# Two graph attention layers with residual connections and layer normalization

A Trainium2 kernel in raw Bass, and a series of changes to it. Each change is traced through the code, then its result is given.

The kernel runs two attention layers over a graph in phases, each a block with one instruction stream per engine. In the edge phase the pool engine gathers node rows by indirect DMA, the tensor, vector and scalar engines turn them into weighted messages, and the vector engine adds the sums from PSUM into `s.acc`. `middle_phase` walks groups of `GRP` = 7 node blocks through a software pipeline set up by `group_slots`: it divides the sums, projects, normalizes and prepares the tables of the second layer. `last_phase` divides the second layer's sums, adds the kept rows, normalizes and stores. Semaphores raised by the producing instructions order the engines, and also order dependent instructions of one engine.

## The inputs

The reference program's inputs, by name, type and shape:

~~~text
x: float32 [6250, 96]
src: int32 [106250]
dst: int32 [106250]
edge_attr_96: float32 [106250, 96]
L0_gnn_W: float32 [96, 96]
L0_gnn_att_src: float32 [4, 24]
L0_gnn_att_dst: float32 [4, 24]
L0_gnn_gat_bias: float32 [96]
L0_gnn_proj_W: float32 [96, 96]
L0_gnn_proj_b: float32 [96]
L0_gnn_ln_g: float32 [96]
L0_gnn_ln_b: float32 [96]
L1_gnn_Wq: float32 [96, 96]
L1_gnn_bq: float32 [96]
L1_gnn_Wk: float32 [96, 96]
L1_gnn_bk: float32 [96]
L1_gnn_We: float32 [96, 96]
L1_gnn_be: float32 [96]
L1_gnn_Wv: float32 [96, 96]
L1_gnn_bv: float32 [96]
~~~

## The kernel

This version passes the check below. Parts that the changes do not touch are left out, as marked.

~~~python
from contextlib import ExitStack
import concourse.bass as bass
import numpy as np
from concourse import mybir
class Bag:
    pass
F32 = mybir.dt.float32
BF16 = mybir.dt.bfloat16
I32 = mybir.dt.int32
ALU = mybir.AluOpType
ACT = mybir.ActivationFunctionType
AX_X = mybir.AxisListType.X
RMAX = bass.bass_isa.ReduceOp.max
P = 128
D = 96
H0, D0 = 4, 24
H1, D1 = 8, 12
SLOPE, EPS = 0.2, 1e-5
ROW0 = D + 2 * H0
GAT0 = D + H0
ACC0 = D + H0
ACC1 = D + H1
QUAD = 4
RING = 4
PAR = 2
GRP = 7
SHIFT = 8192.0
BIG = 3e38
SPREAD_MAX = 60.0
LAST_DST = 1 << 20
# ... lines 31 to 47 left out
def constants(z):
# ... lines 49 to 51 left out
    cols = [
        np.eye(P, dtype=np.float32),
        np.tile(np.arange(P, dtype=np.float32)[None, :], (P, 1)),
# ... lines 55 to 63 left out
    steps = np.tile(np.arange(z.STEPS, dtype=np.float32)[None, :], (P, 1))
# ... lines 65 to 67 left out
def over(ap, n):
    return ap.unsqueeze(len(ap.shape)).to_broadcast([*ap.shape, n])
def across(ap, n):
    return ap.unsqueeze(1).to_broadcast([ap.shape[0], n, ap.shape[1]])
def held(eng, nobody):
    eng.sem_inc(nobody, 1)
def first_phase(nc, z, d, s):
    with ExitStack() as ctx:
        sb = lambda n, sh, dt=F32: ctx.enter_context(nc.sbuf_tensor(n, sh, dt))
        sem = lambda n: ctx.enter_context(nc.semaphore(n))
# ... lines 78 to 99 left out
        WIN = max(b - a for a, b in windows)
# ... lines 101 to 109 left out
        ps = lambda n: ctx.enter_context(nc.psum_tensor(n, [P, 1024], F32))
# ... lines 111 to 113 left out
        EARLY = z.NG // 2
# ... lines 115 to 140 left out
        N_EDGE = 4 * len(spans) + 3
        banks = [(0, min(512, z.STEPS))] + ([(512, z.STEPS - 512)] if z.STEPS > 512 else [])
        KL = z.T - (z.KC - 1) * P
# ... lines 144 to 157 left out
            def _(sp):
                row = lambda v: v.rearrange("(o e) -> o e", o=1)
                sp.dma_start(w_raw[:, :], d.W).then_inc(w_loaded, 16)
                sp.dma_start(s.cst[:, :], d.cst).then_inc(w_loaded, 16)
                sp.dma_start(att[:, 0:1], d.att_src.rearrange("h (e o) -> (h e) o", o=1)).then_inc(w_loaded, 16)
                sp.dma_start(att[:, 1:2], d.att_dst.rearrange("h (e o) -> (h e) o", o=1)).then_inc(w_loaded, 16)
                for n, (a, b) in enumerate(x_cuts):
                    sp.dma_start(s.x_sb[:, a:b, :],
                                 d.x[a * P:b * P, :].rearrange("(b p) e -> p b e", p=P)).then_inc(x_loaded[n], 16)
                sp.wait_ge(x_cleared, 1)
                if z.REST:
                    sp.dma_start(s.x_sb[0:z.REST, z.FULL, :], d.x[z.FULL * P:z.N, :]).then_inc(x_loaded[-1], 16)
                sp.dma_start(pw_raw[:, :], d.proj_W).then_inc(par_loaded, 16)
                sp.dma_start(gbias[:, :], d.gat_bias.rearrange("(e o) -> e o", o=1)).then_inc(par_loaded, 16)
                sp.dma_start(pbias[:, :], row(d.proj_b)).then_inc(par_loaded, 16)
                sp.dma_start(steps[:, :], d.steps).then_inc(par_loaded, 16)
                for n, (w, b) in enumerate(((d.Wk, d.bk), (d.Wv, d.bv), (d.Wq, d.bq))):
                    sp.dma_start(s.w_kvq[0:D, n * D:(n + 1) * D], w).then_inc(par_more, 16)
                    sp.dma_start(s.w_kvq[D:D + 1, n * D:(n + 1) * D], row(b)).then_inc(par_more, 16)
                sp.dma_start(s.w_e[0:D, :], d.We).then_inc(par_more, 16)
                sp.dma_start(s.w_e[D:D + 1, :], row(d.be)).then_inc(par_more, 16)
                sp.dma_start(s.ln_g[:, :], row(d.ln_g).to_broadcast([P, D])).then_inc(par_more, 16)
                sp.dma_start(s.ln_b[:, :], row(d.ln_b).to_broadcast([P, D])).then_inc(par_more, 16)
                sp.wait_ge(tail_loaded, 16)
                sp.dma_start(dst_i[lp:lp + 1, lk, P - z.TAIL:P],
                             d.dst[z.E - z.TAIL:z.E].rearrange("(o e) -> o e", o=1)).then_inc(edges_loaded, 16)
                with sp.Fori(0, z.NG) as g:
                    for n in range(2):
                        sp.wait_ge(h_copied[n], g + 2)
                    sp.dma_start(t0_rows[:, bass.ds(g * GRP, GRP), :],
                                 s.tab0[:, bass.ds(g * GRP, GRP), 0:GAT0]).then_inc(t0_stored, 16)
                sp.wait_ge(bias_made, 1)
                sp.dma_start(s.w_proj[D:D + 1, :], bias2[:, :]).then_inc(par_more, 16)
                sp.wait_ge(par_more, 16 * 11)
                sp.wait_ge(t0_stored, 16 * z.NG)
# ... lines 193 to 293 left out
            def _(pool):
                pool.memset(dst_i[:, :, :], 0).then_inc(cleared, 1)
                pool.memset(src_i[:, :, :], 0).then_inc(cleared, 1)
                pool.memset(first_i[:, :], 0).then_inc(cleared, 1)
                pool.memset(s.x_sb[:, z.FULL:z.NB, :], 0.0).then_inc(x_cleared, 1)
                def rows(first, last):
                    with pool.Fori(first, last) as g:
                        for n, (a, b) in enumerate(parts):
                            pool.wait_ge(x_turned[n], g + 1)
                            held(pool, nobody)
                            pool.tensor_copy(x_g[:, a:b, :], s.x_sb[:, bass.ds(g * GRP + a, b - a), :]).then_inc(x_copied[n], 1)
                pool.wait_ge(x_loaded[0], 16)
                rows(0, EARLY)
                pool.wait_ge(x_loaded[1], 16 * (1 + bool(z.REST)))
                pool.wait_ge(x_cleared, 1)
                rows(EARLY, z.NG)
                pool.wait_ge(viol_in, 1)
                pool.partition_all_reduce(s.viol[:, :], down_max[:, :], P, RMAX).then_inc(viol_out, 1)
                pool.wait_ge(ext_in, 1)
                pool.partition_all_reduce(ext_all[:, :], ext[:, :], P, RMAX).then_inc(ext_out, 1)
# ... lines 314 to 395 left out
def shift_phase(nc, z, d, s):
    with ExitStack() as ctx:
        sb = lambda n, sh, dt=F32: ctx.enter_context(nc.sbuf_tensor(n, sh, dt))
        sem = lambda n: ctx.enter_context(nc.semaphore(n))
# ... lines 400 to 406 left out
        with nc.Block(no_gpsimd_drain=True) as block:
            @block.scalar
            def _(act):
                act.wait_ge(sc, 7)
                act.activation(s.acc[:, 0:z.NB, D:D + H0], own[:, :, :], ACT.Exp).then_inc(own_exp, 1)
            @block.vector
            def _(dve):
                dve.tensor_copy(ad_c[:, :, 0:H0], a_dst).then_inc(sc, 1)
                dve.tensor_tensor(sum_b[:, :, :], s.bound[:, :, :], a_dst, ALU.add).then_inc(sc, 1)
                dve.tensor_tensor(own[:, :, :], a_src, a_dst, ALU.add).then_inc(sc, 1)
                dve.wait_ge(sc, 2)
                dve.scalar_tensor_tensor(out=ad_c[:, :, H0:2 * H0], in0=sum_b[:, :, :], scalar=SLOPE,
                                         in1=sum_b[:, :, :], op0=ALU.mult, op1=ALU.max).then_inc(sc, 1)
                dve.wait_ge(sc, 3)
                dve.scalar_tensor_tensor(out=part[:, :, 0:H0], in0=own[:, :, :], scalar=SLOPE,
                                         in1=own[:, :, :], op0=ALU.mult, op1=ALU.max).then_inc(sc, 1)
                dve.wait_ge(sc, 5)
                dve.tensor_tensor(own[:, :, :], part[:, :, 0:H0], ad_c[:, :, H0:2 * H0], ALU.subtract).then_inc(sc, 1)
                dve.tensor_copy(s.d_tab[:, 0:z.NB, 0, :], ad_c[:, :, :]).then_inc(sc, 1)
                dve.wait_ge(sc, 7)
                dve.tensor_tensor(rest[:, :, :], ad_c[:, :, :], s.d_tab[:, 0:z.NB, 0, :], ALU.subtract).then_inc(sc, 1)
                dve.wait_ge(sc, 8)
                dve.tensor_copy(s.d_tab[:, 0:z.NB, 1, :], rest[:, :, :]).then_inc(sc, 1)
                dve.wait_ge(sc, 9)
                dve.tensor_tensor(part[:, :, :], rest[:, :, :], s.d_tab[:, 0:z.NB, 1, :], ALU.subtract).then_inc(sc, 1)
                dve.wait_ge(sc, 10)
                dve.tensor_copy(s.d_tab[:, 0:z.NB, 2, :], part[:, :, :]).then_inc(sc, 1)
                dve.wait_ge(own_exp, 1)
                for h in range(H0):
                    dve.tensor_tensor(s.acc[:, 0:z.NB, h * D0:(h + 1) * D0], s.tab0[:, :, h * D0:(h + 1) * D0],
                                      s.acc[:, 0:z.NB, D + h:D + h + 1].to_broadcast([P, z.NB, D0]),
                                      ALU.mult).then_inc(sc, 1)
                dve.wait_ge(sc, 11 + H0)
def exact_max_phase(nc, z, d, s):
    with ExitStack() as ctx:
        sb = lambda n, sh, dt=F32: ctx.enter_context(nc.sbuf_tensor(n, sh, dt))
        sem = lambda n: ctx.enter_context(nc.semaphore(n))
# ... lines 444 to 455 left out
        ps_a = ctx.enter_context(nc.psum_tensor("mx_ps_a", [P, 512], F32))
        ps_d = ctx.enter_context(nc.psum_tensor("mx_ps_d", [P, 512], F32))
# ... lines 458 to 460 left out
        HALF = -(-z.STEPS // 2)
        halves = [(0, HALF), (HALF, z.STEPS - HALF)]
        with nc.Block(no_gpsimd_drain=True) as block:
            @block.gpsimd
            def _(pool):
                wide = pool.value_load(s.is_wide[0:1, 0:1], min_val=0, max_val=1)
                with pool.If(wide != 0):
                    with pool.Fori(0, z.STEPS) as t:
                        pool.wait_ge(idx_set, t + 1)
                        pool.sem_inc(tile_in, 1)
                        pool.indirect_dma_start(rows[:, :], None, d.T0,
                                                bass.IndirectOffsetOnAxis(ap=idx[:, 0:1], axis=0)).then_inc(landed, 16)
                with pool.Else():
                    pool.sem_inc(tile_in, 1)
            @block.tensor
            def _(pe):
                wide = pe.value_load(s.is_wide[0:1, 0:1], min_val=0, max_val=1)
                with pe.If(wide != 0):
                    pe.wait_ge(pos_set, 1)
                    pe.matmul(ps_a[:, 0:HALF], pos_p[:, :], s.block_f[:, 0:HALF], start=True, stop=True)
                    pe.matmul(ps_d[:, 0:z.STEPS - HALF], pos_p[:, :], s.block_f[:, HALF:z.STEPS],
                              start=True, stop=True).then_inc(block_out, 1)
                    with pe.Fori(0, z.STEPS) as t:
                        pe.wait_ge(spread_set, t + 1)
                        for h in range(H0):
                            pe.matmul(ps_a[:, h * P:(h + 1) * P], wide_s[:, h, :], s.ident[:, :], start=True, stop=True)
                        pe.matmul(ps_d[:, 0:P], wide_s[:, H0, :], s.ident[:, :], start=True, stop=True).then_inc(turned, 1)
                with pe.Else():
                    pe.sem_inc(turned, 1)
            @block.vector
            def _(dve):
                wide = dve.value_load(s.is_wide[0:1, 0:1], min_val=0, max_val=1)
                with dve.If(wide != 0):
                    dve.memset(pos_p[:, :], float(P)).then_inc(pos_set, 1)
                    dve.wait_ge(block_out, 1)
                    for (at, w), ps in zip(halves, (ps_a, ps_d)):
                        dve.tensor_tensor(dst_abs[:, at:at + w], s.rel0[:, at:at + w], ps[:, 0:w], ALU.add).then_inc(abs_done, 1)
                    dve.wait_ge(abs_done, 2)
                    dve.tensor_copy(s.bound[:, :, :], s.tab0[:, :, D:D + H0]).then_inc(step, 1)
                    dve.wait_ge(step, 1)
                    PER = 6 + 5 * z.NB
                    with dve.Fori(0, z.STEPS) as t:
                        base = dve.snap(t * PER + 1)
                        dve.tensor_copy(dst_col[:, :], dst_abs[:, bass.ds(t, 1)]).then_inc(step, 1)
                        dve.tensor_copy(idx[:, :], s.src_idx[:, bass.ds(t, 1)]).then_inc(idx_set, 1)
                        dve.wait_ge(landed, t * 16 + 16)
                        for h in range(H0):
                            dve.tensor_scalar(wide_s[:, h, :], rows[:, D + h:D + h + 1].to_broadcast([P, P]), 1.0, None,
                                              ALU.mult).then_inc(step, 1)
                        dve.wait_ge(step, base + 5)
                        dve.tensor_scalar(wide_s[:, H0, :], dst_col[:, 0:1].to_broadcast([P, P]), 1.0, None,
                                          ALU.mult).then_inc(spread_set, 1)
                        dve.wait_ge(turned, t + 1)
                        dve.tensor_copy(a_all[:, :, :].rearrange("p h e -> p (h e)"), ps_a[:, :])
                        dve.tensor_copy(dst_all[:, :], ps_d[:, 0:P]).then_inc(step, 1)
                        with dve.Fori(0, z.NB) as b:
                            at = dve.snap(base + 6 + b * 5)
                            dve.wait_ge(step, at)
                            dve.tensor_copy(nb_col[:, :], s.node_no[:, bass.ds(b, 1)]).then_inc(step, 1)
                            dve.wait_ge(step, at + 1)
                            dve.tensor_scalar(limit[:, :], dst_all[:, :], nb_col[:, 0:1], BIG,
                                              ALU.is_equal, ALU.mult).then_inc(step, 1)
                            dve.wait_ge(step, at + 2)
                            dve.scalar_tensor_tensor(out=cand[:, :, :], in0=across(limit[:, :], H0), scalar=BIG / 2,
                                                     in1=a_all[:, :, :], op0=ALU.subtract, op1=ALU.min).then_inc(step, 1)
                            dve.wait_ge(step, at + 3)
                            dve.tensor_reduce(best[:, :], cand[:, :, :], AX_X, ALU.max).then_inc(step, 1)
                            dve.wait_ge(step, at + 4)
                            dve.tensor_tensor(s.bound[:, bass.ds(b, 1), :].rearrange("p o h -> p (o h)"),
                                              s.bound[:, bass.ds(b, 1), :].rearrange("p o h -> p (o h)"),
                                              best[:, :], ALU.max).then_inc(step, 1)
                        dve.wait_ge(step, base + PER)
                with dve.Else():
                    dve.sem_inc(step, 1)
def edge_phase(nc, z, d, s, layer):
# ... lines 536 to 541 left out
    with ExitStack() as ctx:
        sb = lambda n, sh, dt=F32: ctx.enter_context(nc.sbuf_tensor(f"{n}{layer}", sh, dt))
        ps = lambda n, sh: ctx.enter_context(nc.psum_tensor(f"{n}{layer}", sh, F32))
        sem = lambda n: ctx.enter_context(nc.semaphore(f"{n}{layer}"))
# ... lines 546 to 566 left out
        DST_PAR = 1 if second else PAR
# ... lines 568 to 589 left out
        def in_slots(eng, first, last, slot):
            n_pass = eng.value_load(s.passes[0:1, 0:1], min_val=1, max_val=z.NB)
            with eng.Fori(0, n_pass) as p:
# ... lines 593 to 608 left out
                if eng is nc.vector:
                    dve = eng
                    dve.wait_ge(acc_done, (base + z.NQ + PAR) * QUAD)
                    dve.tensor_scalar(s.rel[:, :], s.rel[:, :], -float(P), None, ALU.add).then_inc(rows_ready, 1)
                    dve.tensor_scalar(s.block_row[:, :], s.block_row[:, :], 1, None, ALU.add).then_inc(rows_ready, 1)
        def steps_of(it, n):
            return bass.ds(it * (RING * QUAD) + n * QUAD, QUAD)
        with nc.Block(no_gpsimd_drain=True) as block:
            @block.gpsimd
            def _(pool):
                def slot(k, base, it, rounds, has):
                    pool.wait_ge(idx_ready, base + (k + 1))
                    pool.wait_ge(msg_done, base + (k + 1))
                    pool.sem_inc(pool_go, 1)
                    for j in range(QUAD):
                        pool.indirect_dma_start(got[:, k % RING, j, :], None, table,
                                                bass.IndirectOffsetOnAxis(ap=idx[:, k % RING, j:j + 1], axis=0)
                                                ).then_inc(gathered[k % RING], 16)
                in_slots(pool, 0, 0, slot)
            @block.sync
            def _(sp):
                if not second:
                    return
                regs = [sp.alloc_register(f"edge_at{j}") for j in range(QUAD)]
                def slot(k, base, it, rounds, has):
                    sp.reg_load(regs, s.edge_row[0:1, steps_of(it, k)])
                    sp.wait_ge(attr_turned, base + (k + 1))
                    for j in range(QUAD):
                        at = sp.snap(regs[j], min_val=0, max_val=z.E - P)
                        sp.dma_start(attr[:, k % RING, j, :], d.attr[bass.ds(at, P), :]).then_inc(attr_in[k % RING], 16)
                in_slots(sp, 0, 0, slot)
            @block.scalar
            def _(act):
                act.sem_inc(hot_t_done, PAR)
                if second:
                    act.sem_inc(attr_t_done, PAR)
                def slot(k, base, it, rounds, has):
                    if has(0):
                        n = k
                        act.wait_ge(score_done, base + (n + 1 + SCORE0))
                        act.wait_ge(sum_done, base + (n - PAR + RING + 1))
                        act.activation(msg[:, n % PAR, :, D:wide], sc_c[:, n % PAR, :, :], ACT.Exp).then_inc(exp_done, 1)
                    if has(2):
                        n = k + 2
                        act.wait_ge(hot_turned, base + (n + 1))
                        act.wait_ge(dst_done, base + (n + 1))
                        act.activation(hot_t[:, n % PAR, :, :], ps_hot[:, n % PAR, :, :], ACT.Copy).then_inc(hot_t_done, 1)
                        if second:
                            act.wait_ge(attr_turned, base + (n + RING + 1))
                            act.wait_ge(e_done, base + (n + 1))
                            act.activation(attr_t[0:D, n % PAR, :, :], ps_attr[0:D, n % PAR, :, :],
                                           ACT.Copy).then_inc(attr_t_done, 1)
                in_slots(act, -2, 0, slot)
            @block.tensor
            def _(pe):
# ... lines 664 to 668 left out
                regs = [pe.alloc_register(f"block_at{layer}_{j}") for j in range(QUAD)]
                def slot(k, base, it, rounds, has):
                    if has(-1):
                        n = k - 1
# ... lines 673 to 711 left out
                in_slots(pe, -2, 1, slot)
            @block.vector
            def _(dve):
                dve.sem_inc(rows_ready, 2)
                dve.sem_inc(msg_done, RING)
                dve.sem_inc(dst_used, DST_PAR)
                dve.sem_inc(acc_done, QUAD * PAR)
                if second:
                    dve.sem_inc(e_used, 1)
                regs = [[dve.alloc_register(f"sum_at{layer}_{n}_{j}") for j in range(QUAD)] for n in range(PAR)]
                def slot(k, base, it, rounds, has):
                    def add(j):
                        if not has(-2):
                            return
                        n = k - 2
                        if j == 0:
                            dve.wait_ge(sum_done, base + (n + RING + 1))
                        b = dve.snap(regs[n % PAR][j], min_val=0, max_val=z.BROWS - 1)
                        to = acc[:, bass.ds(b, 1), 0:wide].rearrange("p o e -> p (o e)")
                        dve.wait_ge(acc_done, (base + (n + PAR)) * QUAD + j)
                        dve.tensor_tensor(to, to, ps_acc[:, n % PAR, j * wide:(j + 1) * wide], ALU.add).then_inc(acc_done, 1)
                    add(0)
                    add(1)
                    if has(-1):
                        n = k - 1
                        dve.wait_ge(exp_done, base + (n + 1))
                        val = got[:, n % RING, :, D:2 * D] if second else got[:, n % RING, :, 0:D]
                        dve.tensor_tensor(msg[:, n % PAR, :, 0:D].rearrange("p j (h e) -> p j h e", e=hd),
                                          val.rearrange("p j (h e) -> p j h e", e=hd),
                                          over(msg[:, n % PAR, :, D:wide], hd), ALU.mult).then_inc(msg_done, 1)
                    if has(3):
                        n = k + 3
                        dve.tensor_copy(idx[:, n % RING, :], s.src_idx[:, steps_of(it, n)]).then_inc(idx_ready, 1)
                    if has(0):
                        dve.wait_ge(gathered[k % RING], (rounds + (k // RING + 1)) * (16 * QUAD))
# ... lines 747 to 750 left out
                        if second:
                            dve.tensor_tensor(prod[:, par, :, :], rows[:, :, 0:D], at, ALU.mult).then_inc(dst_used, 1)
                        else:
                            dve.tensor_tensor(sc_a[:, par, :, :], rows[:, :, D:D + H0], at[:, :, 0:H0], ALU.add).then_inc(mid_a, 1)
                    add(2)
                    if has(0):
                        if second:
                            dve.wait_ge(e_done, base + (k + PAR + 1))
                            dve.wait_ge(dst_used, base + (k + 2))
                            dve.tensor_tensor(prod_e[:, par, :, :], prod[:, par, :, :],
                                              ps_e[:, 0:QUAD * D].rearrange("p (j e) -> p j e", j=QUAD),
                                              ALU.mult).then_inc(e_used, 1)
                        else:
                            dve.wait_ge(mid_a, base + (k + 1))
                            dve.scalar_tensor_tensor(out=sc_b[:, par, :, :], in0=sc_a[:, par, :, :], scalar=SLOPE,
                                                     in1=sc_a[:, par, :, :], op0=ALU.mult, op1=ALU.max).then_inc(mid_b, 1)
                    if has(2):
                        n = k + 2
                        dve.wait_ge(sum_done, base + (n + 1))
                        dve.tensor_tensor(hot[:, n % RING, :, :], across(s.iota[:, :], QUAD),
                                          over(s.rel[:, steps_of(it, n)], P), ALU.is_equal).then_inc(hot_done, 1)
                    if has(-1):
                        dve.reg_load(regs[(k - 1) % PAR], s.block_row[0:1, steps_of(it, k - 1)])
                    if has(0):
                        if second:
                            dve.wait_ge(e_used, base + (k + 2))
                            dve.tensor_reduce(sc_a[:, par, :, :].rearrange("p j h -> p (j h)"),
                                              prod_e[:, par, :, :].rearrange("p j (h e) -> p (j h) e", e=D1),
                                              AX_X, ALU.add).then_inc(mid_a, 1)
                        else:
                            dve.wait_ge(mid_b, base + (k + 1))
                            dve.tensor_tensor(sc_d[:, par, :, :], sc_b[:, par, :, :], at[:, :, H0:2 * H0],
# ... lines 783 to 794 left out
def group_slots(eng, n, first, last, slot):
    for g in range(first, 1):
        slot(g, lambda c, g=g: 0 <= g + c < n)
    with eng.Fori(1, n + first) as g:
        slot(g, lambda c: True)
    for g in range(n + first, n + last):
        slot(g, lambda c, g=g: 0 <= g + c < n)
def statistics(dve, v, stats, mean_var, stats_done, nobody, at, var_out, asked):
    for j in range(GRP):
        ins = dve.bn_stats(stats[:, j, :], v[:, j, :])
    ins.then_inc(stats_done, 1)
    dve.wait_ge(stats_done, at * 2 + 1)
    held(dve, nobody)
    for j in range(GRP):
        ins = dve.bn_aggr(mean_var[:, j, :], stats[:, j, :])
    ins.then_inc(stats_done, 1)
    dve.wait_ge(stats_done, at * 2 + 2)
    dve.tensor_scalar(var_out, mean_var[:, :, 1], EPS, None, ALU.add).then_inc(asked, 1)
def scale_and_bias(dve, mean_var, dev, inv, bias, root, inv_done, scaled, at):
    dve.wait_ge(root, at + 1)
    dve.reciprocal(inv, dev).then_inc(inv_done, 1)
    dve.wait_ge(inv_done, at + 1)
    dve.scalar_tensor_tensor(out=bias, in0=mean_var[:, :, 0], scalar=-1.0, in1=inv,
                             op0=ALU.mult, op1=ALU.mult).then_inc(scaled, 1)
def normalize(act, out, v, inv, bias, done):
    for j in range(GRP):
        ins = act.activation(out[:, j, :], v[:, j, :], ACT.Identity, scale=inv[:, j:j + 1], bias=bias[:, j:j + 1])
    ins.then_inc(done, 1)
def middle_phase(nc, z, d, s):
    with ExitStack() as ctx:
        sb = lambda n, sh, dt=F32: ctx.enter_context(nc.sbuf_tensor(f"mid_{n}", sh, dt))
        sem = lambda n: ctx.enter_context(nc.semaphore(f"mid_{n}"))
        inv = sb("inv", [P, z.NB, H0])
        agg = sb("agg", [P, GRP, D])
        agg_t = sb("agg_t", [D + 1, GRP * P])
        v1 = sb("v1", [P, GRP, D])
        n1g = sb("n1g", [P, GRP, D])
        xb = sb("xb", [P, GRP, D])
        v2 = sb("v2", [P, GRP, D])
        x1g = sb("x1g", [P, GRP, D])
        stats = [sb(f"stats{n}", [P, GRP, 6]) for n in range(2)]
        mean_var = [sb(f"mean_var{n}", [P, GRP, 2]) for n in range(2)]
# ... lines 837 to 843 left out
        ps_t = ctx.enter_context(nc.psum_tensor("mid_ps_t", [P, 1024], F32))
        ps_z = ctx.enter_context(nc.psum_tensor("mid_ps_z", [P, 1024], F32))
        ps_k = ctx.enter_context(nc.psum_tensor("mid_ps_k", [P, 4, 512], F32))
# ... lines 847 to 863 left out
        NG = z.NG
        def blocks(g, a=0, b=GRP):
            return bass.ds(g * GRP + a, b - a)
        with nc.Block(no_gpsimd_drain=True) as block:
            @block.sync
            def _(sp):
                with sp.Fori(0, NG) as g:
                    sp.wait_ge(kv_copied, g * 2 + 2)
                    sp.dma_start(t1_rows[:, blocks(g), :], kv[:, :, :]).then_inc(t1_stored, 16)
                sp.wait_ge(t1_stored, 16 * (NG + 1))
            @block.scalar
            def _(act):
                act.sem_inc(t1_stored, 16)
                act.sem_inc(normed, 1)
                def project(g, n):
                    a, b = parts[n]
                    act.wait_ge(k_done, g * 2 + (n - 1))
                    if n == 0:
                        act.wait_ge(t1_stored, g * 16)
                        act.wait_ge(split_done, g)
                    held(act, nobody)
                    act.activation(kv[:, a:b, :], ps_k[:, 0:b - a, 0:2 * D], ACT.Copy).then_inc(kv_copied, 1)
                    for to in (s.q_tab[:, blocks(g - 1, a, b), 0, :], q[:, a:b, :]):
                        ins = act.activation(to, ps_k[:, 0:b - a, 2 * D:3 * D], ACT.Copy,
                                             scale=1.0 / float(np.sqrt(D1)))
                    ins.then_inc(q_copied, 1)
                def slot(g, has):
                    if has(0):
                        act.wait_ge(scaled, g + 1)
                        act.wait_ge(x1_kept, g + 1)
                        held(act, nobody)
                        normalize(act, x1g, v2, inv_dev[1], bias, normed)
                    if has(1):
                        act.wait_ge(asked[0], g + 2)
                        act.activation(dev[0][:, :], dev[0][:, :], ACT.Sqrt).then_inc(root[0], 1)
                    if has(-1):
                        project(g, 0)
                    if has(2):
                        act.wait_ge(agg_turned, g + 4)
                        act.activation(agg_t[0:D, 0:4 * P], ps_t[0:D, 0:4 * P], ACT.Copy)
                        act.activation(agg_t[0:D, 4 * P:GRP * P], ps_t[0:D, 4 * P:GRP * P], ACT.Copy).then_inc(agg_copied, 1)
                    if has(-1):
                        project(g, 1)
                    if has(0):
                        act.wait_ge(x1_turned, g + 1)
                        act.activation(s.x_t1[0:D, 0, 0:4 * P], ps_t[0:D, 0:4 * P], ACT.Copy)
                        act.activation(s.x_t1[0:D, 0, 4 * P:GRP * P], ps_t[0:D, 4 * P:GRP * P], ACT.Copy).then_inc(x1_copied, 1)
                    if has(1):
                        act.wait_ge(asked[1], g + 2)
                        act.activation(dev[1][:, :], dev[1][:, :], ACT.Sqrt).then_inc(root[1], 1)
                    if has(3):
                        act.wait_ge(agg_done, g + 4)
                        held(act, nobody)
                        act.activation(s.acc[:, blocks(g + 3), :], over(zeros[:, :], ACC1), ACT.Copy).then_inc(cleared, 1)
                group_slots(act, NG, -3, 1, slot)
            @block.tensor
            def _(pe):
                pe.wait_ge(ones_set, 2)
                pe.sem_inc(agg_turned, 1)
                def project(g, n):
                    a, b = parts[n]
                    for j in range(a, b):
                        ins = pe.matmul(ps_k[:, j - a, 0:3 * D], s.x_t1[:, 0, j * P:(j + 1) * P],
                                        s.w_kvq[:, :], start=True, stop=True)
                    ins.then_inc(k_done, 1)
                def slot(g, has):
# ... lines 930 to 932 left out
                    if has(2):
                        pe.wait_ge(agg_done, g + 3)
                        for j in range(GRP):
                            ins = pe.transpose(ps_t[0:D, j * P:(j + 1) * P], agg[:, j, :], s.ident[:, :])
# ... lines 937 to 955 left out
            def _(pool):
                pool.sem_inc(split_done, 1)
                pool.sem_inc(x1_kept, 1)
                def slot(g, has):
                    if has(1):
                        pool.wait_ge(v2_done, g + 2)
                        held(pool, nobody)
                        pool.tensor_tensor(xb[:, :, :], s.x_sb[:, blocks(g + 1), :], across(s.ln_b[:, :], GRP),
                                           ALU.add).then_inc(xb_done, 1)
                    if has(0):
                        pool.wait_ge(normed, g + 2)
                        held(pool, nobody)
                        pool.tensor_copy(s.x1[:, blocks(g), :], x1g[:, :, :]).then_inc(x1_kept, 1)
                    if has(-1):
                        pool.wait_ge(q_copied, g * 2)
                        held(pool, nobody)
                        to = s.q_tab[:, blocks(g - 1), :, :]
                        pool.tensor_tensor(to[:, :, 1, :], q[:, :, :], to[:, :, 0, :], ALU.subtract)
                        pool.tensor_tensor(q_r[:, :, :], q[:, :, :], to[:, :, 0, :], ALU.subtract).then_inc(split_step, 1)
                        pool.wait_ge(split_step, g)
                        held(pool, nobody)
                        pool.tensor_tensor(to[:, :, 2, :], q_r[:, :, :], to[:, :, 1, :], ALU.subtract).then_inc(split_done, 1)
                group_slots(pool, NG, -3, 1, slot)
                pool.wait_ge(split_done, NG + 1)
                pool.wait_ge(x1_kept, NG + 1)
            @block.vector
            def _(dve):
                dve.memset(agg_t[:, :], 1.0).then_inc(ones_set, 1)
                dve.memset(zeros[:, :], 0.0).then_inc(ones_set, 1)
                dve.reciprocal(inv[:, :, :], s.acc[:, 0:z.NB, D:ACC0]).then_inc(inv_set, 1)
                dve.tensor_copy(s.rel[:, :], s.rel0[:, :]).then_inc(ones_set, 1)
                dve.tensor_copy(s.block_row[:, :], s.block_row0[:, :]).then_inc(ones_set, 1)
                dve.sem_inc(v2_done, 1)
                dve.sem_inc(z_read, 1)
                dve.wait_ge(ones_set, 2)
                dve.wait_ge(inv_set, 1)
                def slot(g, has):
                    if has(0):
                        scale_and_bias(dve, mean_var[1], dev[1][:, :], inv_dev[1][:, :], bias[:, :], root[1],
                                       inv_done[1], scaled, g)
                    if has(1):
                        dve.wait_ge(z_done, g + 2)
                        for a, b in parts:
                            ins = dve.tensor_tensor(v1[:, a:b, :], s.x_sb[:, blocks(g + 1, a, b), :],
                                                    ps_z[:, :].rearrange("p (j c) -> p j c", c=P)[:, a:b, 0:D], ALU.add)
                        ins.then_inc(z_read, 1)
                        dve.wait_ge(z_read, g + 3)
                        statistics(dve, v1, stats[0], mean_var[0], stats_done[0], nobody, g + 1, dev[0][:, :], asked[0])
                        for j in range(GRP):
                            ins = dve.scalar_tensor_tensor(out=n1g[:, j, :], in0=v1[:, j, :], scalar=mean_var[0][:, j, 0:1],
                                                           in1=s.ln_g[:, :], op0=ALU.subtract, op1=ALU.mult)
                        ins.then_inc(g_done, 1)
                    if has(1):
                        dve.wait_ge(root[0], g + 2)
                        dve.reciprocal(inv_dev[0][:, :], dev[0][:, :]).then_inc(inv_done[0], 1)
                    if has(3):
                        dve.wait_ge(agg_turned, g + 4)
                        dve.tensor_tensor(agg[:, :, :].rearrange("p j (h e) -> p j h e", e=D0),
                                          s.acc[:, blocks(g + 3), 0:D].rearrange("p j (h e) -> p j h e", e=D0),
                                          over(inv[:, blocks(g + 3), :], D0), ALU.mult).then_inc(agg_done, 1)
                    if has(1):
                        dve.wait_ge(inv_done[0], g + 2)
                        dve.wait_ge(g_done, g + 2)
                        dve.wait_ge(xb_done, g + 2)
                        dve.wait_ge(normed, g + 2)
                        held(dve, nobody)
                        for j in range(GRP):
                            ins = dve.scalar_tensor_tensor(out=v2[:, j, :], in0=n1g[:, j, :], scalar=inv_dev[0][:, j:j + 1],
                                                           in1=xb[:, j, :], op0=ALU.mult, op1=ALU.add)
                        ins.then_inc(v2_done, 1)
                        dve.wait_ge(v2_done, g + 3)
                        statistics(dve, v2, stats[1], mean_var[1], stats_done[1], nobody, g + 1, dev[1][:, :], asked[1])
                group_slots(dve, NG, -3, 0, slot)
                dve.wait_ge(cleared, NG)
def last_phase(nc, z, d, s):
    with ExitStack() as ctx:
        sb = lambda n, sh, dt=F32: ctx.enter_context(nc.sbuf_tensor(f"end_{n}", sh, dt))
        sem = lambda n: ctx.enter_context(nc.semaphore(f"end_{n}"))
        den = sb("den", [P, z.NB, H1])
        inv = sb("inv", [P, z.NB, H1])
        out1 = sb("out1", [P, PAR, GRP, D])
        v = sb("v", [P, PAR, GRP, D])
        stats = sb("stats", [P, GRP, 6])
        mean_var = sb("mean_var", [P, GRP, 2])
        dev = sb("dev", [P, PAR, GRP])
        inv_dev = sb("inv_dev", [P, PAR, GRP])
        bias = sb("bias", [P, PAR, GRP])
        den_done, inv_set, out_done, v_done = sem("den_done"), sem("inv_set"), sem("out_done"), sem("v_done")
        stats_done, asked, root, nobody = sem("stats_done"), sem("asked"), sem("root"), sem("nobody")
        inv_done, scaled, y_done, stored = sem("inv_done"), sem("scaled"), sem("y_done"), sem("stored")
        with nc.Block(no_gpsimd_drain=True) as block:
            @block.gpsimd
            def _(pool):
                for g in range(z.NG):
                    at, par = slice(g * GRP, (g + 1) * GRP), g % PAR
                    pool.wait_ge(inv_set, 1 + (g > 0))
                    pool.tensor_tensor(out1[:, par, :, :].rearrange("p j (h e) -> p j h e", e=D1),
                                       s.acc[:, at, 0:D].rearrange("p j (h e) -> p j h e", e=D1),
                                       over(inv[:, at, :], D1), ALU.mult).then_inc(out_done, 1)
                    pool.wait_ge(out_done, g + 1)
                    if g >= PAR:
                        pool.wait_ge(y_done, g - PAR + 1)
                    pool.tensor_tensor(v[:, par, :, :], s.x1[:, at, :], out1[:, par, :, :], ALU.add).then_inc(v_done, 1)
            @block.scalar
            def _(act):
                for g in range(z.NG):
                    par = g % PAR
                    act.wait_ge(asked, g + 1)
                    act.activation(dev[:, par, :], dev[:, par, :], ACT.Sqrt).then_inc(root, 1)
                    act.wait_ge(scaled, g + 1)
                    normalize(act, s.x_sb[:, g * GRP:(g + 1) * GRP, :], v[:, par, :, :], inv_dev[:, par, :],
                              bias[:, par, :], y_done)
            @block.vector
            def _(dve):
                dve.tensor_scalar(den[:, :, :], s.acc[:, 0:z.NB, D:ACC1], 1e-6, None, ALU.add).then_inc(den_done, 1)
                dve.wait_ge(den_done, 1)
                dve.reciprocal(inv[:, 0:GRP, :], den[:, 0:GRP, :]).then_inc(inv_set, 1)
                dve.reciprocal(inv[:, GRP:, :], den[:, GRP:, :]).then_inc(inv_set, 1)
                for g in range(z.NG):
                    par = g % PAR
                    dve.wait_ge(v_done, g + 1)
                    statistics(dve, v[:, par, :, :], stats, mean_var, stats_done, nobody, g, dev[:, par, :], asked)
                    if g >= PAR:
                        dve.wait_ge(y_done, g - PAR + 1)
                    scale_and_bias(dve, mean_var, dev[:, par, :], inv_dev[:, par, :], bias[:, par, :], root,
                                   inv_done, scaled, g)
            @block.sync
            def _(sp):
                n_stores = 0
                for g in range(z.NG):
                    a, b = g * GRP, min((g + 1) * GRP, z.FULL)
                    sp.wait_ge(y_done, g + 1)
                    if b > a:
                        sp.dma_start(d.out[a * P:b * P, :].rearrange("(b p) e -> p b e", p=P),
                                     s.x_sb[:, a:b, :]).then_inc(stored, 16)
                        n_stores += 1
                    if z.REST and g * GRP <= z.FULL < (g + 1) * GRP:
                        sp.dma_start(d.out[z.FULL * P:z.N, :], s.x_sb[0:z.REST, z.FULL, :]).then_inc(stored, 16)
                        n_stores += 1
                sp.wait_ge(stored, 16 * n_stores)
def build(nc, z, d, where):
    d.T0 = nc.dram_tensor("T0", [z.NB * P, GAT0], F32).ap()
    d.T1 = nc.dram_tensor("T1", [z.NB * P, 2 * D], F32).ap()
    with ExitStack() as ctx:
        def sb(name, shape, dt=F32):
            return ctx.enter_context(nc.sbuf_tensor(name, shape, dt))
# ... lines 1102 to 1127 left out
        with nc.sbuf_tensor("tab0", [P, z.NB, ROW0], F32) as s.tab0, nc.sbuf_tensor("bound", [P, z.NB, H0], F32) as s.bound:
# ... lines 1129 to 1136 left out
_INS = ['x', 'src', 'dst', 'edge_attr_96', 'L0_gnn_W', 'L0_gnn_att_src', 'L0_gnn_att_dst', 'L0_gnn_gat_bias',
        'L0_gnn_proj_W', 'L0_gnn_proj_b', 'L0_gnn_ln_g', 'L0_gnn_ln_b', 'L1_gnn_Wq', 'L1_gnn_bq', 'L1_gnn_Wk',
        'L1_gnn_bk', 'L1_gnn_We', 'L1_gnn_be', 'L1_gnn_Wv', 'L1_gnn_bv']
def program(nc, inputs):
# ... lines 1141 to 1144 left out
    def given(name):
        a = arrays[name]
        return nc.dram_tensor(f"in_{name}_dram", a.shape, mybir.dt.from_np(a.dtype), kind="ExternalInput").ap()
# ... lines 1148 to 1152 left out
    d.out = nc.dram_tensor("out_0_dram", (z.N, D), F32, kind="ExternalOutput").ap()
# ... lines 1154 to 1163 left out
~~~

## The check

Each version is built for the chip and then run in the instruction-level simulator with its race detector on. The run must end, and the outputs must be finite and agree with the reference within bounds. A version can fail by a data race (a PSUM bank conflict among them), a semaphore race, a deadlock, NaN or inf, wrong values, a read of memory that it has not written, or a refusal by the build. The simulator fills memory that was never written with NaN and refuses most reads of bytes that still belong to an earlier tile.

## Change 1, to the kernel above

~~~diff
--- before.py
+++ after.py
@@ -718,15 +718,16 @@
                 dve.sem_inc(acc_done, QUAD * PAR)
                 if second:
                     dve.sem_inc(e_used, 1)
-                regs = [[dve.alloc_register(f"sum_at{layer}_{n}_{j}") for j in range(QUAD)] for n in range(PAR)]
+                regs = [dve.alloc_register(f"sum_at{layer}_{j}") for j in range(QUAD)]
                 def slot(k, base, it, rounds, has):
                     def add(j):
                         if not has(-2):
                             return
                         n = k - 2
                         if j == 0:
+                            dve.reg_load(regs, s.block_row[0:1, steps_of(it, n)])
                             dve.wait_ge(sum_done, base + (n + RING + 1))
-                        b = dve.snap(regs[n % PAR][j], min_val=0, max_val=z.BROWS - 1)
+                        b = dve.snap(regs[j], min_val=0, max_val=z.BROWS - 1)
                         to = acc[:, bass.ds(b, 1), 0:wide].rearrange("p o e -> p (o e)")
                         dve.wait_ge(acc_done, (base + (n + PAR)) * QUAD + j)
                         dve.tensor_tensor(to, to, ps_acc[:, n % PAR, j * wide:(j + 1) * wide], ALU.add).then_inc(acc_done, 1)
@@ -769,8 +770,6 @@
                         dve.wait_ge(sum_done, base + (n + 1))
                         dve.tensor_tensor(hot[:, n % RING, :, :], across(s.iota[:, :], QUAD),
                                           over(s.rel[:, steps_of(it, n)], P), ALU.is_equal).then_inc(hot_done, 1)
-                    if has(-1):
-                        dve.reg_load(regs[(k - 1) % PAR], s.block_row[0:1, steps_of(it, k - 1)])
                     if has(0):
                         if second:
                             dve.wait_ge(e_used, base + (k + 2))
@@ -1046,9 +1045,9 @@
         with nc.Block(no_gpsimd_drain=True) as block:
             @block.gpsimd
             def _(pool):
+                pool.wait_ge(inv_set, 1)
                 for g in range(z.NG):
                     at, par = slice(g * GRP, (g + 1) * GRP), g % PAR
-                    pool.wait_ge(inv_set, 1 + (g > 0))
                     pool.tensor_tensor(out1[:, par, :, :].rearrange("p j (h e) -> p j h e", e=D1),
                                        s.acc[:, at, 0:D].rearrange("p j (h e) -> p j h e", e=D1),
                                        over(inv[:, at, :], D1), ALU.mult).then_inc(out_done, 1)
@@ -1069,8 +1068,7 @@
             def _(dve):
                 dve.tensor_scalar(den[:, :, :], s.acc[:, 0:z.NB, D:ACC1], 1e-6, None, ALU.add).then_inc(den_done, 1)
                 dve.wait_ge(den_done, 1)
-                dve.reciprocal(inv[:, 0:GRP, :], den[:, 0:GRP, :]).then_inc(inv_set, 1)
-                dve.reciprocal(inv[:, GRP:, :], den[:, GRP:, :]).then_inc(inv_set, 1)
+                dve.reciprocal(inv[:, :, :], den[:, :, :]).then_inc(inv_set, 1)
                 for g in range(z.NG):
                     par = g % PAR
                     dve.wait_ge(v_done, g + 1)
~~~

The change gives the vector engine one set of `regs`, loaded from `s.block_row` in `add(0)` instead of a slot earlier, and merges the two reciprocals of `last_phase` under one `inv_set` wait. Two things are to be checked: whether `regs` hold the rows of step `n` at every `add(j)`, and whether `wait_ge(inv_set, 1)` covers every slice of `inv` that the pool engine reads.

`add(j)` sets `n = k - 2` and, for `j == 0`, issues `dve.reg_load(regs, s.block_row[0:1, steps_of(it, n)])`. `steps_of` spans `QUAD` = 4 columns, one per register. `add(0)` is the slot's first printed call, before `add(1)` and `add(2)`, and the next load is in slot `k + 1`. Each `dve.snap(regs[j], ...)` of slot `k` therefore takes the row of step `k - 2`, and one set of registers is enough. `in_slots` rewrites `s.block_row` behind `dve.wait_ge(acc_done, (base + z.NQ + PAR) * QUAD)`, a count that includes every add of the pass, so no load of a pass reads the rows of the next. Each load also comes later in the vector stream than the one it replaces, so it is no closer to the rewrite before its pass.

In `last_phase`, `dve.reciprocal(inv[:, :, :], den[:, :, :]).then_inc(inv_set, 1)` is the only writer of `inv`. It covers all `z.NB` blocks and raises `inv_set` once. The Trainium skill's page "PSUM — Partial Sum Buffer" says that an increment attached to an engine instruction fires on its completion. `pool.wait_ge(inv_set, 1)` stands ahead of the loop, so every `inv[:, at, :]` that the pool engine multiplies by is already written.

Verdict: it passes the check.

Result: the version passed the check.

## Change 2, on top of change 1

~~~diff
--- before.py
+++ after.py
@@ -823,7 +823,7 @@
     with ExitStack() as ctx:
         sb = lambda n, sh, dt=F32: ctx.enter_context(nc.sbuf_tensor(f"mid_{n}", sh, dt))
         sem = lambda n: ctx.enter_context(nc.semaphore(f"mid_{n}"))
-        inv = sb("inv", [P, z.NB, H0])
+        inv = sb("inv", [P, GRP, H0])
         agg = sb("agg", [P, GRP, D])
         agg_t = sb("agg_t", [D + 1, GRP * P])
         v1 = sb("v1", [P, GRP, D])
@@ -910,10 +910,6 @@
                     if has(1):
                         act.wait_ge(asked[1], g + 2)
                         act.activation(dev[1][:, :], dev[1][:, :], ACT.Sqrt).then_inc(root[1], 1)
-                    if has(3):
-                        act.wait_ge(agg_done, g + 4)
-                        held(act, nobody)
-                        act.activation(s.acc[:, blocks(g + 3), :], over(zeros[:, :], ACC1), ACT.Copy).then_inc(cleared, 1)
                 group_slots(act, NG, -3, 1, slot)
             @block.tensor
             def _(pe):
@@ -981,13 +977,11 @@
             def _(dve):
                 dve.memset(agg_t[:, :], 1.0).then_inc(ones_set, 1)
                 dve.memset(zeros[:, :], 0.0).then_inc(ones_set, 1)
-                dve.reciprocal(inv[:, :, :], s.acc[:, 0:z.NB, D:ACC0]).then_inc(inv_set, 1)
                 dve.tensor_copy(s.rel[:, :], s.rel0[:, :]).then_inc(ones_set, 1)
                 dve.tensor_copy(s.block_row[:, :], s.block_row0[:, :]).then_inc(ones_set, 1)
                 dve.sem_inc(v2_done, 1)
                 dve.sem_inc(z_read, 1)
                 dve.wait_ge(ones_set, 2)
-                dve.wait_ge(inv_set, 1)
                 def slot(g, has):
                     if has(0):
                         scale_and_bias(dve, mean_var[1], dev[1][:, :], inv_dev[1][:, :], bias[:, :], root[1],
@@ -1004,14 +998,17 @@
                             ins = dve.scalar_tensor_tensor(out=n1g[:, j, :], in0=v1[:, j, :], scalar=mean_var[0][:, j, 0:1],
                                                            in1=s.ln_g[:, :], op0=ALU.subtract, op1=ALU.mult)
                         ins.then_inc(g_done, 1)
+                    if has(3):
+                        dve.reciprocal(inv[:, :, :], s.acc[:, blocks(g + 3), D:ACC0]).then_inc(inv_set, 1)
                     if has(1):
                         dve.wait_ge(root[0], g + 2)
                         dve.reciprocal(inv_dev[0][:, :], dev[0][:, :]).then_inc(inv_done[0], 1)
                     if has(3):
+                        dve.wait_ge(inv_set, g + 4)
                         dve.wait_ge(agg_turned, g + 4)
                         dve.tensor_tensor(agg[:, :, :].rearrange("p j (h e) -> p j h e", e=D0),
                                           s.acc[:, blocks(g + 3), 0:D].rearrange("p j (h e) -> p j h e", e=D0),
-                                          over(inv[:, blocks(g + 3), :], D0), ALU.mult).then_inc(agg_done, 1)
+                                          over(inv[:, :, :], D0), ALU.mult).then_inc(agg_done, 1)
                     if has(1):
                         dve.wait_ge(inv_done[0], g + 2)
                         dve.wait_ge(g_done, g + 2)
@@ -1024,6 +1021,10 @@
                         ins.then_inc(v2_done, 1)
                         dve.wait_ge(v2_done, g + 3)
                         statistics(dve, v2, stats[1], mean_var[1], stats_done[1], nobody, g + 1, dev[1][:, :], asked[1])
+                    if has(3):
+                        dve.wait_ge(agg_done, g + 4)
+                        dve.tensor_scalar(s.acc[:, blocks(g + 3), :], over(zeros[:, :], ACC1), 1.0, None,
+                                          ALU.mult).then_inc(cleared, 1)
                 group_slots(dve, NG, -3, 0, slot)
                 dve.wait_ge(cleared, NG)
 def last_phase(nc, z, d, s):
@@ -1045,9 +1046,9 @@
         with nc.Block(no_gpsimd_drain=True) as block:
             @block.gpsimd
             def _(pool):
-                pool.wait_ge(inv_set, 1)
                 for g in range(z.NG):
                     at, par = slice(g * GRP, (g + 1) * GRP), g % PAR
+                    pool.wait_ge(inv_set, 1 + (g > 0))
                     pool.tensor_tensor(out1[:, par, :, :].rearrange("p j (h e) -> p j h e", e=D1),
                                        s.acc[:, at, 0:D].rearrange("p j (h e) -> p j h e", e=D1),
                                        over(inv[:, at, :], D1), ALU.mult).then_inc(out_done, 1)
@@ -1068,7 +1069,8 @@
             def _(dve):
                 dve.tensor_scalar(den[:, :, :], s.acc[:, 0:z.NB, D:ACC1], 1e-6, None, ALU.add).then_inc(den_done, 1)
                 dve.wait_ge(den_done, 1)
-                dve.reciprocal(inv[:, :, :], den[:, :, :]).then_inc(inv_set, 1)
+                dve.reciprocal(inv[:, 0:GRP, :], den[:, 0:GRP, :]).then_inc(inv_set, 1)
+                dve.reciprocal(inv[:, GRP:, :], den[:, GRP:, :]).then_inc(inv_set, 1)
                 for g in range(z.NG):
                     par = g % PAR
                     dve.wait_ge(v_done, g + 1)
~~~

The change computes `inv` per group in `middle_phase`, moves the clearing of `s.acc` from the scalar to the vector engine, and splits the reciprocal of `last_phase` in two. Two things are to be checked: whether each group's reciprocal into `inv` is ordered against the multiplies that read it, and whether `s.acc` is cleared only after both of its group's reads have finished.

`inv` now holds one group. In slot `g` the vector engine issues `dve.reciprocal(inv[:, :, :], s.acc[:, blocks(g + 3), D:ACC0])`, raising `inv_set` once. Slots start at `g` = -3, so the count after that reciprocal is `g + 4`, exactly what `dve.wait_ge(inv_set, g + 4)` asks before the multiply reads `inv`. Against the next overwrite stands `dve.wait_ge(agg_done, g + 4)` at the end of the slot: it holds the vector stream until this slot's multiply has finished, ahead of the reciprocal of slot `g + 1`.

Two instructions read a group's `s.acc`: the reciprocal reads columns `D:ACC0` and the multiply reads `0:D`. The clearing `dve.tensor_scalar(s.acc[:, blocks(g + 3), :], ...)` follows the `inv_set` wait and the `agg_done` wait, so both reads are complete. Its source `zeros` is written by the second of the instructions that raise `ones_set`, ahead of `dve.wait_ge(ones_set, 2)`. Each clear raises `cleared`, NG in all, which satisfies `dve.wait_ge(cleared, NG)`.

In `last_phase`, group 0 waits for the first reciprocal's count, on a queue that the PSUM page of the Trainium skill calls strict FIFO. Later groups wait for both counts.

Verdict: it passes the check.

Result: the version passed the check.

## Change 3, on top of change 2

~~~diff
--- before.py
+++ after.py
@@ -1031,54 +1031,51 @@
     with ExitStack() as ctx:
         sb = lambda n, sh, dt=F32: ctx.enter_context(nc.sbuf_tensor(f"end_{n}", sh, dt))
         sem = lambda n: ctx.enter_context(nc.semaphore(f"end_{n}"))
-        den = sb("den", [P, z.NB, H1])
-        inv = sb("inv", [P, z.NB, H1])
-        out1 = sb("out1", [P, PAR, GRP, D])
+        den = sb("den", [P, GRP, H1])
+        inv = sb("inv", [P, GRP, H1])
+        out1 = sb("out1", [P, GRP, D])
         v = sb("v", [P, PAR, GRP, D])
         stats = sb("stats", [P, GRP, 6])
-        mean_var = sb("mean_var", [P, GRP, 2])
-        dev = sb("dev", [P, PAR, GRP])
-        inv_dev = sb("inv_dev", [P, PAR, GRP])
-        bias = sb("bias", [P, PAR, GRP])
-        den_done, inv_set, out_done, v_done = sem("den_done"), sem("inv_set"), sem("out_done"), sem("v_done")
-        stats_done, asked, root, nobody = sem("stats_done"), sem("asked"), sem("root"), sem("nobody")
+        mean_var = sb("mean_var", [P, PAR, GRP, 2])
+        dev = sb("dev", [P, GRP])
+        inv_dev = sb("inv_dev", [P, GRP])
+        bias = sb("bias", [P, GRP])
+        step, stats_done, asked, root, nobody = sem("step"), sem("stats_done"), sem("asked"), sem("root"), sem("nobody")
         inv_done, scaled, y_done, stored = sem("inv_done"), sem("scaled"), sem("y_done"), sem("stored")
+        blocks = lambda g: bass.ds(g * GRP, GRP) if not isinstance(g, int) else slice(g * GRP, (g + 1) * GRP)
         with nc.Block(no_gpsimd_drain=True) as block:
-            @block.gpsimd
-            def _(pool):
-                for g in range(z.NG):
-                    at, par = slice(g * GRP, (g + 1) * GRP), g % PAR
-                    pool.wait_ge(inv_set, 1 + (g > 0))
-                    pool.tensor_tensor(out1[:, par, :, :].rearrange("p j (h e) -> p j h e", e=D1),
-                                       s.acc[:, at, 0:D].rearrange("p j (h e) -> p j h e", e=D1),
-                                       over(inv[:, at, :], D1), ALU.mult).then_inc(out_done, 1)
-                    pool.wait_ge(out_done, g + 1)
-                    if g >= PAR:
-                        pool.wait_ge(y_done, g - PAR + 1)
-                    pool.tensor_tensor(v[:, par, :, :], s.x1[:, at, :], out1[:, par, :, :], ALU.add).then_inc(v_done, 1)
             @block.scalar
             def _(act):
                 for g in range(z.NG):
-                    par = g % PAR
                     act.wait_ge(asked, g + 1)
-                    act.activation(dev[:, par, :], dev[:, par, :], ACT.Sqrt).then_inc(root, 1)
+                    act.activation(dev[:, :], dev[:, :], ACT.Sqrt).then_inc(root, 1)
                     act.wait_ge(scaled, g + 1)
-                    normalize(act, s.x_sb[:, g * GRP:(g + 1) * GRP, :], v[:, par, :, :], inv_dev[:, par, :],
-                              bias[:, par, :], y_done)
+                    normalize(act, s.x_sb[:, blocks(g), :], v[:, g % PAR, :, :], inv_dev, bias, y_done)
             @block.vector
             def _(dve):
-                dve.tensor_scalar(den[:, :, :], s.acc[:, 0:z.NB, D:ACC1], 1e-6, None, ALU.add).then_inc(den_done, 1)
-                dve.wait_ge(den_done, 1)
-                dve.reciprocal(inv[:, 0:GRP, :], den[:, 0:GRP, :]).then_inc(inv_set, 1)
-                dve.reciprocal(inv[:, GRP:, :], den[:, GRP:, :]).then_inc(inv_set, 1)
-                for g in range(z.NG):
-                    par = g % PAR
-                    dve.wait_ge(v_done, g + 1)
-                    statistics(dve, v[:, par, :, :], stats, mean_var, stats_done, nobody, g, dev[:, par, :], asked)
-                    if g >= PAR:
-                        dve.wait_ge(y_done, g - PAR + 1)
-                    scale_and_bias(dve, mean_var, dev[:, par, :], inv_dev[:, par, :], bias[:, par, :], root,
-                                   inv_done, scaled, g)
+                for g in range(-1, z.NG):
+                    if g + 1 < z.NG:
+                        n = g + 1
+                        dve.tensor_scalar(den[:, :, :], s.acc[:, blocks(n), D:ACC1], 1e-6, None, ALU.add).then_inc(step, 1)
+                        dve.wait_ge(step, 4 * n + 1)
+                        dve.reciprocal(inv[:, :, :], den[:, :, :]).then_inc(step, 1)
+                        dve.wait_ge(step, 4 * n + 2)
+                        dve.tensor_tensor(out1[:, :, :].rearrange("p j (h e) -> p j h e", e=D1),
+                                          s.acc[:, blocks(n), 0:D].rearrange("p j (h e) -> p j h e", e=D1),
+                                          over(inv[:, :, :], D1), ALU.mult).then_inc(step, 1)
+                        dve.wait_ge(step, 4 * n + 3)
+                        if n >= PAR:
+                            dve.wait_ge(y_done, n - 1)
+                        dve.tensor_tensor(v[:, n % PAR, :, :], s.x1[:, blocks(n), :], out1[:, :, :], ALU.add).then_inc(step, 1)
+                        dve.wait_ge(step, 4 * n + 4)
+                    if g >= 0:
+                        dve.wait_ge(y_done, g) if g else None
+                        scale_and_bias(dve, mean_var[:, g % PAR, :, :], dev[:, :], inv_dev[:, :], bias[:, :], root,
+                                       inv_done, scaled, g)
+                    if g + 1 < z.NG:
+                        n = g + 1
+                        statistics(dve, v[:, n % PAR, :, :], stats, mean_var[:, n % PAR, :, :], stats_done, nobody, n,
+                                   dev[:, :], asked)
             @block.sync
             def _(sp):
                 n_stores = 0
~~~

The change moves the pool engine's work in `last_phase` to the vector engine, computes `den`, `inv` and `out1` per group, and keeps single `dev`, `inv_dev` and `bias` buffers. Two things are to be checked: whether `dev`, `inv_dev` and `bias` are rewritten only after the previous group's readers finish, and whether the `y_done` waits protect both halves of `v` without a circular wait.

`statistics` for group `n` writes `dev` after `scale_and_bias` for group `n - 1`. That call waited for `root` at `n`, so the scalar engine's square root in `dev` was done, and for `inv_done` at `n`, so the reciprocal had read `dev`. `inv_dev` and `bias` are read by `normalize` of group `g - 1`, which raises `y_done` to `g`. `dve.wait_ge(y_done, g) if g else None` stands before `scale_and_bias` rewrites them for group `g`, and group 0 has no earlier reader.

Half `n % PAR` of `v` was last used by group `n - 2`. Its `bn_stats` reads ended under `stats_done`, and its `normalize` raises `y_done` to `n - 1`, the value awaited before the add. Each group raises `step` four times, matching the waits `4 * n + 1` to `4 * n + 4`, so `den`, `inv` and `out1` are free again before the next group.

In iteration `g` the vector engine thus waits for `y_done` at `g`, meaning group `g - 1`. That group needs `asked` at `g`, raised in iteration `g - 2`, and `scaled` at `g`, raised in iteration `g - 1`. Both come earlier, so no circle closes.

Verdict: it passes the check.

Result: the version passed the check.
